# Pacing of the gather loop on the GpSimd queue with a scratch fill

A Trainium2 kernel in raw Bass, reviewed for correctness before it was run.

## The reference

~~~python
import numpy as np
import jax
import jax.numpy as jnp
def _softmax(x, axis=-1):
    return jax.nn.softmax(x, axis=axis)
def _gelu(x):
    return jax.nn.gelu(x, approximate=True)
def _silu(x):
    return jax.nn.silu(x)
def _sigmoid(x):
    return jax.nn.sigmoid(x)
def _layernorm(x, axis=-1, eps=1e-05):
    m = jnp.mean(x, axis=axis, keepdims=True)
    v = jnp.var(x, axis=axis, keepdims=True)
    return (x - m) / jnp.sqrt(v + eps)
def _scatter_add(tgt, idx, src, axis=0):
    return tgt.at[idx].add(src)
def _segment_sum(src, seg, n):
    return jax.ops.segment_sum(src, seg, n)
kernel_name = 'mk_conv_preact_d2_conv_nchw1024_r2_9e8e17'
def setup_inputs(seed: int=0):
    np.random.seed(seed)
    _w = jnp.asarray
    def _rec_inputs():
        import jax
        import jax.numpy as jnp
        _gk = jax.random.key(seed)
        x = -0.0003929 + 0.9999 * jax.random.normal(jax.random.fold_in(_gk, 1), (16, 512, 32, 32), jnp.float32)
        return x
    x = _rec_inputs()
    def _L0_conv_setup():
        import jax, jax.numpy as jnp
        import numpy as np
        from jax import lax
        GROUPS = 8
        K = 3
        STRIDE = 1
        PAD = 1
        key = jax.random.key(seed)
        k1, k2, k3 = jax.random.split(key, 3)
        B, Cin, H, Wd = (16, 512, 32, 32)
        gin = Cin // GROUPS
        gout = 512 // GROUPS
        x = jax.random.normal(k1, (B, Cin, H, Wd), dtype=jnp.float32)
        W = jax.random.normal(k2, (GROUPS, gout, gin * K * K), dtype=jnp.float32) * 0.02
        b = jax.random.normal(k3, (GROUPS, gout), dtype=jnp.float32) * 0.02
        return {'x': x, 'W': W, 'b': b}
    _L0_conv_all = _L0_conv_setup()
    _L0_conv_in = {k: v for k, v in _L0_conv_all.items() if k in ('W', 'b')}
    del _L0_conv_all
    def _L1_conv_setup():
        import jax, jax.numpy as jnp
        import numpy as np
        EPS = 1e-05
        def _bn(x, g, b, m, v):
            s = (g / jnp.sqrt(v + EPS))[None, :, None, None]
            return (x - m[None, :, None, None]) * s + b[None, :, None, None]
        def _conv1x1(x, w, b):
            return jnp.einsum('bihw,oi->bohw', x, w) + b[None, :, None, None]
        def _conv3x3(x, w, b):
            y = jax.lax.conv_general_dilated(x, w, (1, 1), ((1, 1), (1, 1)), dimension_numbers=('NCHW', 'OIHW', 'NCHW'))
            return y + b[None, :, None, None]
        def _deform_conv3x3(x, offset, w, b):
            B, C, H, W = x.shape
            off = offset.reshape(B, 9, 2, H, W)
            dy, dx = (off[:, :, 0], off[:, :, 1])
            k = jnp.arange(9)
            ky = (k // 3 - 1).astype(x.dtype)
            kx = (k % 3 - 1).astype(x.dtype)
            hh = jnp.arange(H, dtype=x.dtype)
            ww = jnp.arange(W, dtype=x.dtype)
            py = hh[None, None, :, None] + ky[None, :, None, None] + dy
            px = ww[None, None, None, :] + kx[None, :, None, None] + dx
            y0 = jnp.floor(py)
            x0 = jnp.floor(px)
            ly = py - y0
            lx = px - x0
            y0i = y0.astype(jnp.int32)
            x0i = x0.astype(jnp.int32)
            xf = x.reshape(B, C, H * W)
            def gather(yi, xi):
                valid = (yi >= 0) & (yi < H) & (xi >= 0) & (xi < W)
                idx = jnp.clip(yi, 0, H - 1) * W + jnp.clip(xi, 0, W - 1)
                idx = idx.reshape(B, 1, -1)
                g = jnp.take_along_axis(xf, jnp.broadcast_to(idx, (B, C, idx.shape[-1])), axis=2)
                return g.reshape(B, C, 9, H, W) * valid[:, None].astype(x.dtype)
            v00 = gather(y0i, x0i)
            v01 = gather(y0i, x0i + 1)
            v10 = gather(y0i + 1, x0i)
            v11 = gather(y0i + 1, x0i + 1)
            wy1 = ly[:, None]
            wy0 = 1.0 - wy1
            wx1 = lx[:, None]
            wx0 = 1.0 - wx1
            val = v00 * wy0 * wx0 + v01 * wy0 * wx1 + v10 * wy1 * wx0 + v11 * wy1 * wx1
            Co = w.shape[0]
            return jnp.einsum('bckhw,ock->bohw', val, w.reshape(Co, C, 9)) + b[None, :, None, None]
        key = jax.random.key(seed)
        ks = jax.random.split(key, 24)
        B, Cin, H, W = (16, 512, 32, 32)
        C = 128
        f = jnp.float32
        d = {}
        d['x'] = jax.random.normal(ks[0], (B, Cin, H, W), f)
        d['conv1_w'] = jax.random.normal(ks[1], (C, Cin), f) * (1.0 / np.sqrt(Cin))
        d['conv1_b'] = jax.random.normal(ks[2], (C,), f) * 0.05
        d['bn1_g'] = jax.random.uniform(ks[3], (C,), f, 0.5, 1.5)
        d['bn1_b'] = jax.random.normal(ks[4], (C,), f) * 0.05
        d['bn1_m'] = jax.random.normal(ks[5], (C,), f) * 0.05
        d['bn1_v'] = jax.random.uniform(ks[6], (C,), f, 0.5, 1.5)
        d['off_w'] = jax.random.normal(ks[7], (18, C, 3, 3), f) * 0.01
        d['off_b'] = jax.random.normal(ks[8], (18,), f) * 0.01
        d['dconv_w'] = jax.random.normal(ks[9], (C, C, 3, 3), f) * (1.0 / np.sqrt(9 * C))
        d['dconv_b'] = jax.random.normal(ks[10], (C,), f) * 0.05
        d['bn2_g'] = jax.random.uniform(ks[11], (C,), f, 0.5, 1.5)
        d['bn2_b'] = jax.random.normal(ks[12], (C,), f) * 0.05
        d['bn2_m'] = jax.random.normal(ks[13], (C,), f) * 0.05
        d['bn2_v'] = jax.random.uniform(ks[14], (C,), f, 0.5, 1.5)
        d['conv2_w'] = jax.random.normal(ks[15], (4 * C, C), f) * (1.0 / np.sqrt(C))
        d['conv2_b'] = jax.random.normal(ks[16], (4 * C,), f) * 0.05
        d['bn3_g'] = jax.random.uniform(ks[17], (4 * C,), f, 0.5, 1.5)
        d['bn3_b'] = jax.random.normal(ks[18], (4 * C,), f) * 0.05
        d['bn3_m'] = jax.random.normal(ks[19], (4 * C,), f) * 0.05
        d['bn3_v'] = jax.random.uniform(ks[20], (4 * C,), f, 0.5, 1.5)
        return d
    _L1_conv_all = _L1_conv_setup()
    _L1_conv_in = {k: v for k, v in _L1_conv_all.items() if k in ('conv1_w', 'conv1_b', 'bn1_g', 'bn1_b', 'bn1_m', 'bn1_v', 'off_w', 'off_b', 'dconv_w', 'dconv_b', 'bn2_g', 'bn2_b', 'bn2_m', 'bn2_v', 'conv2_w', 'conv2_b', 'bn3_g', 'bn3_b', 'bn3_m', 'bn3_v')}
    del _L1_conv_all
    return {'x': x, 'L0_conv_W': _L0_conv_in['W'], 'L0_conv_b': _L0_conv_in['b'], 'L1_conv_conv1_w': _L1_conv_in['conv1_w'], 'L1_conv_conv1_b': _L1_conv_in['conv1_b'], 'L1_conv_bn1_g': _L1_conv_in['bn1_g'], 'L1_conv_bn1_b': _L1_conv_in['bn1_b'], 'L1_conv_bn1_m': _L1_conv_in['bn1_m'], 'L1_conv_bn1_v': _L1_conv_in['bn1_v'], 'L1_conv_off_w': _L1_conv_in['off_w'], 'L1_conv_off_b': _L1_conv_in['off_b'], 'L1_conv_dconv_w': _L1_conv_in['dconv_w'], 'L1_conv_dconv_b': _L1_conv_in['dconv_b'], 'L1_conv_bn2_g': _L1_conv_in['bn2_g'], 'L1_conv_bn2_b': _L1_conv_in['bn2_b'], 'L1_conv_bn2_m': _L1_conv_in['bn2_m'], 'L1_conv_bn2_v': _L1_conv_in['bn2_v'], 'L1_conv_conv2_w': _L1_conv_in['conv2_w'], 'L1_conv_conv2_b': _L1_conv_in['conv2_b'], 'L1_conv_bn3_g': _L1_conv_in['bn3_g'], 'L1_conv_bn3_b': _L1_conv_in['bn3_b'], 'L1_conv_bn3_m': _L1_conv_in['bn3_m'], 'L1_conv_bn3_v': _L1_conv_in['bn3_v']}
def reference(x, L0_conv_W, L0_conv_b, L1_conv_conv1_w, L1_conv_conv1_b, L1_conv_bn1_g, L1_conv_bn1_b, L1_conv_bn1_m, L1_conv_bn1_v, L1_conv_off_w, L1_conv_off_b, L1_conv_dconv_w, L1_conv_dconv_b, L1_conv_bn2_g, L1_conv_bn2_b, L1_conv_bn2_m, L1_conv_bn2_v, L1_conv_conv2_w, L1_conv_conv2_b, L1_conv_bn3_g, L1_conv_bn3_b, L1_conv_bn3_m, L1_conv_bn3_v):
    import jax
    import jax.numpy as jnp
    def _L0_conv_ref(x, W, b):
        import jax, jax.numpy as jnp
        import numpy as np
        from jax import lax
        GROUPS = 8
        K = 3
        STRIDE = 1
        PAD = 1
        B, Cin, H, Wd = x.shape
        G, gout, _ = W.shape
        gin = Cin // G
        kernel = W.reshape(G * gout, gin, K, K)
        out = lax.conv_general_dilated(x, kernel, window_strides=(STRIDE, STRIDE), padding=[(PAD, PAD), (PAD, PAD)], dimension_numbers=('NCHW', 'OIHW', 'NCHW'), feature_group_count=G)
        out = out + b.reshape(-1)[None, :, None, None]
        Ho = (H + 2 * PAD - K) // STRIDE + 1
        Wo = (Wd + 2 * PAD - K) // STRIDE + 1
        L = Ho * Wo
        out = out.reshape(B, G, gout, L).transpose(0, 1, 3, 2)
        out = out.reshape(B, G * gout, Ho, Wo)
        return out
    def _L1_conv_ref(x, conv1_w, conv1_b, bn1_g, bn1_b, bn1_m, bn1_v, off_w, off_b, dconv_w, dconv_b, bn2_g, bn2_b, bn2_m, bn2_v, conv2_w, conv2_b, bn3_g, bn3_b, bn3_m, bn3_v):
        import jax, jax.numpy as jnp
        import numpy as np
        EPS = 1e-05
        def _bn(x, g, b, m, v):
            s = (g / jnp.sqrt(v + EPS))[None, :, None, None]
            return (x - m[None, :, None, None]) * s + b[None, :, None, None]
        def _conv1x1(x, w, b):
            return jnp.einsum('bihw,oi->bohw', x, w) + b[None, :, None, None]
        def _conv3x3(x, w, b):
            y = jax.lax.conv_general_dilated(x, w, (1, 1), ((1, 1), (1, 1)), dimension_numbers=('NCHW', 'OIHW', 'NCHW'))
            return y + b[None, :, None, None]
        def _deform_conv3x3(x, offset, w, b):
            B, C, H, W = x.shape
            off = offset.reshape(B, 9, 2, H, W)
            dy, dx = (off[:, :, 0], off[:, :, 1])
            k = jnp.arange(9)
            ky = (k // 3 - 1).astype(x.dtype)
            kx = (k % 3 - 1).astype(x.dtype)
            hh = jnp.arange(H, dtype=x.dtype)
            ww = jnp.arange(W, dtype=x.dtype)
            py = hh[None, None, :, None] + ky[None, :, None, None] + dy
            px = ww[None, None, None, :] + kx[None, :, None, None] + dx
            y0 = jnp.floor(py)
            x0 = jnp.floor(px)
            ly = py - y0
            lx = px - x0
            y0i = y0.astype(jnp.int32)
            x0i = x0.astype(jnp.int32)
            xf = x.reshape(B, C, H * W)
            def gather(yi, xi):
                valid = (yi >= 0) & (yi < H) & (xi >= 0) & (xi < W)
                idx = jnp.clip(yi, 0, H - 1) * W + jnp.clip(xi, 0, W - 1)
                idx = idx.reshape(B, 1, -1)
                g = jnp.take_along_axis(xf, jnp.broadcast_to(idx, (B, C, idx.shape[-1])), axis=2)
                return g.reshape(B, C, 9, H, W) * valid[:, None].astype(x.dtype)
            v00 = gather(y0i, x0i)
            v01 = gather(y0i, x0i + 1)
            v10 = gather(y0i + 1, x0i)
            v11 = gather(y0i + 1, x0i + 1)
            wy1 = ly[:, None]
            wy0 = 1.0 - wy1
            wx1 = lx[:, None]
            wx0 = 1.0 - wx1
            val = v00 * wy0 * wx0 + v01 * wy0 * wx1 + v10 * wy1 * wx0 + v11 * wy1 * wx1
            Co = w.shape[0]
            return jnp.einsum('bckhw,ock->bohw', val, w.reshape(Co, C, 9)) + b[None, :, None, None]
        out = jax.nn.relu(_bn(_conv1x1(x, conv1_w, conv1_b), bn1_g, bn1_b, bn1_m, bn1_v))
        offset = _conv3x3(out, off_w, off_b)
        out = _deform_conv3x3(out, offset, dconv_w, dconv_b)
        out = _bn(out, bn2_g, bn2_b, bn2_m, bn2_v)
        out = _conv1x1(out, conv2_w, conv2_b)
        out = jax.nn.relu(_bn(out, bn3_g, bn3_b, bn3_m, bn3_v))
        return out
    def _gn(v, G=32, eps=1e-05):
        B_, C_, H_, W_ = v.shape
        g = v.reshape(B_, G, C_ // G, H_, W_)
        m = jnp.mean(g, axis=(2, 3, 4), keepdims=True)
        s = jnp.var(g, axis=(2, 3, 4), keepdims=True)
        return ((g - m) / jnp.sqrt(s + eps)).reshape(v.shape)
    def _ln_c(v, eps=1e-06):
        m = jnp.mean(v, axis=1, keepdims=True)
        s = jnp.var(v, axis=1, keepdims=True)
        return (v - m) / jnp.sqrt(s + eps)
    def _ln_t(v, eps=1e-05):
        m = jnp.mean(v, axis=-1, keepdims=True)
        s = jnp.var(v, axis=-1, keepdims=True)
        return (v - m) / jnp.sqrt(s + eps)
    def _to_tokens(v):
        B_, C_, H_, W_ = v.shape
        return v.reshape(B_, C_, H_ * W_).transpose(0, 2, 1)
    def _from_tokens(t, like):
        B_, C_, H_, W_ = like.shape
        return t.transpose(0, 2, 1).reshape(B_, C_, H_, W_)
    x = x + _L0_conv_ref(_gn(x), L0_conv_W, L0_conv_b)
    x = x + _L1_conv_ref(_gn(x), L1_conv_conv1_w, L1_conv_conv1_b, L1_conv_bn1_g, L1_conv_bn1_b, L1_conv_bn1_m, L1_conv_bn1_v, L1_conv_off_w, L1_conv_off_b, L1_conv_dconv_w, L1_conv_dconv_b, L1_conv_bn2_g, L1_conv_bn2_b, L1_conv_bn2_m, L1_conv_bn2_v, L1_conv_conv2_w, L1_conv_conv2_b, L1_conv_bn3_g, L1_conv_bn3_b, L1_conv_bn3_m, L1_conv_bn3_v)
    return x
_drawn_inputs = setup_inputs
def setup_inputs(seed=0):
    import zlib
    import numpy as np
    out = dict(_drawn_inputs(seed))
    spreads = {}
    factors = {'L0_conv_b': 3.177, 'L1_conv_off_b': 7.272}
    for name, (base, spread) in spreads.items():
        noise = np.random.default_rng([zlib.crc32(name.encode()), seed]).standard_normal(out[name].shape)
        drawn = base * np.exp(spread * noise) if base else spread * noise
        out[name] = jnp.asarray(drawn.astype(out[name].dtype))
    for name, factor in factors.items():
        out[name] = (out[name] * factor).astype(out[name].dtype)
    return out
~~~

## The kernel before

This version passed the check below.

Parts that the change does not touch are left out, as marked.

~~~python
import concourse.bass as bass
from concourse import mybir
from contextlib import ExitStack
def build_program(nc, x, w_group, b_group, w_in, w_off, b_off, w_def, w_out, bn, eye, fold, blocks, offset_fold,
                  grid, tables, out):
    f32, f16, i32, u32 = mybir.dt.float32, mybir.dt.float16, mybir.dt.int32, mybir.dt.uint32
    ALU = mybir.AluOpType
    ACT = mybir.ActivationFunctionType
    IMAGES, CHANNELS, HEIGHT, WIDTH = 16, 512, 32, 32
    PIX = HEIGHT * WIDTH
    HALF = PIX // 2
    HROWS = HEIGHT // 2
    QUADS = CHANNELS // 128
    GROUPS = 8
    GIN = CHANNELS // GROUPS
    TAPS = 9
    PITCH = WIDTH + 2
    PLANE = PITCH * (HEIGHT + 2)
    TILES = 9
    ROWS = TILES * 128
    HPLANE = PITCH * (HEIGHT + 3)
    NDX = ROWS + PITCH
    CH = 128
    OFFS = 2 * TAPS
    CHUNKS = 2 * TAPS
    SLOTS = CHUNKS
    SHIFT = 7
    RING = 3
    TBUFS = 3
    PER = 4
    ROW = 4 * CH
    COLS = PIX // GIN
    XBUFS = 4
    EPS = 1e-5
    ctx = ExitStack()
    with ctx:
        def sb(name, shape, dt):
            return ctx.enter_context(nc.sbuf_tensor("sb_" + name, shape, dt))
        def sem(name):
            return ctx.enter_context(nc.semaphore(name))
        xs = sb("xs", [128, XBUFS, QUADS, PIX], f32)
        split1 = sb("split1", [128, GROUPS, PLANE], f16)
        wg = sb("wg", [128, GROUPS, TAPS, 2 * GIN], f16)
        conv_sb = sb("conv_sb", [128, 3, PIX], f32)
        norm1 = sb("norm1", [128, PIX], f32)
        diff = sb("diff", [128, NDX + 2 * ROWS], f32)
        h_sb = sb("h_sb", [128, HPLANE], f32)
        h_split = sb("h_split", [128, 2, HPLANE], f16)
        table_sb = sb("table_sb", [128, TBUFS, ROW], f32)
        rows = sb("rows", [128, RING * PER, ROW], f32)
        val = sb("val", [128, 2, PER * CH], f32)
        valT = sb("valT", [128, 2, HALF], f32)
        w1 = sb("w1", [128, QUADS * CH], f32)
        w1_norm = sb("w1_norm", [128, QUADS * CH], f32)
        wo = sb("wo", [128, TAPS, 64], f16)
        wd = sb("wd", [128, TAPS * CH], f32)
        w2 = sb("w2", [128, QUADS * 128], f32)
        mid = sb("mid", [128, HALF], f32)
        res = sb("res", [128, QUADS, HALF], f32)
        eye_sb = sb("eye_sb", [128, 128], f32)
        blocks_sb = sb("blocks_sb", [128, 128], f32)
        fold_sb = sb("fold_sb", [128, GIN], f32)
        ofold_sb = sb("ofold_sb", [128, 2 * OFFS], f32)
        grid_sb = sb("grid_sb", [128, 8 * OFFS], f32)
        bias0 = sb("bias0", [128, GROUPS], f32)
        bias_off = sb("bias_off", [128, 1], f32)
        eps_sb = sb("eps_sb", [128, 1], f32)
        bn_sb = sb("bn_sb", [128, 6, 5], f32)
        bn_s = sb("bn_s", [128, 6], f32)
        bn_t = sb("bn_t", [128, 6], f32)
        bn_tmp = sb("bn_tmp", [128, 6], f32)
        raw2 = sb("raw2", [128, 2, 6], f32)
        sums1 = sb("sums1", [128, 2, QUADS], f32)
        mv2 = sb("mv2", [128, QUADS, 2], f32)
        gs1 = sb("gs1", [128, 6, QUADS], f32)
        gs2 = sb("gs2", [128, 6, QUADS], f32)
        h_bias = sb("h_bias", [128, 1], f32)
        pos = sb("pos", [128, 8 * OFFS], f32)
        posi = sb("posi", [128, 8 * OFFS], i32)
        posf = sb("posf", [128, 8 * OFFS], f32)
        posg = sb("posg", [128, 8 * OFFS], f32)
        frac = sb("frac", [128, 2, 8, TAPS, 2], f32)
        ridx = sb("ridx", [128, 2, 8, TAPS], i32)
        dx, dy, dxy = diff[:, 0:NDX], diff[:, NDX:NDX + ROWS], diff[:, NDX + ROWS:NDX + 2 * ROWS]
        offs_sb = w1_norm
        raw_wg = rows[:, :, :].rearrange("p a b -> p (a b)")[:, 0:GROUPS * TAPS * GIN]
        raw_wo = diff[:, 0:TAPS * OFFS]
        banks = [ctx.enter_context(nc.psum_tensor(f"bank{n}", [128, 512], f32)) for n in range(8)]
        pair_ps = banks[0:2]
        shuf_ps = banks[2]
        small_ps = banks[3]
        stat1_ps = small_ps[:, 0:2 * QUADS]
        stat2_ps = small_ps[:, 2 * QUADS:4 * QUADS]
        shift_ps = small_ps[:, 32:33]
        offT_ps = small_ps[:, 64:64 + 8 * OFFS]
        valT_ps = banks[4:6]
        def_ps = banks[6]
        out_ps = banks[7]
        weights_in = sem("weights_in")
        consts_in = sem("consts_in")
        pool_passed = sem("pool_passed")
        dve_passed = sem("dve_passed")
        zeroed = sem("zeroed")
        w_high = sem("w_high")
        w_rounded = sem("w_rounded")
        w_low = sem("w_low")
        bn_chain = sem("bn_chain")
        bn_sqrt = sem("bn_sqrt")
        x_loaded = [[sem(f"x_loaded{p}{q}") for q in range(QUADS)] for p in (0, 1)]
        sums_done = sem("sums_done")
        mean1_done = sem("mean1_done")
        read1_done = sem("read1_done")
        chain1 = sem("chain1")
        var1_done = sem("var1_done")
        root1_done = sem("root1_done")
        scale1_done = sem("scale1_done")
        norm1_done = sem("norm1_done")
        low1_done = sem("low1_done")
        stats2_done = sem("stats2_done")
        agg2_chain = sem("agg2_chain")
        mean2_done = sem("mean2_done")
        read2_done = sem("read2_done")
        square2 = sem("square2")
        recip2 = sem("recip2")
        var2_done = sem("var2_done")
        root2_done = sem("root2_done")
        scale2_done = sem("scale2_done")
        w1_done = sem("w1_done")
        shift_done = sem("shift_done")
        bias_done = sem("bias_done")
        conv_done = sem("conv_done")
        conv_out = sem("conv_out")
        shuf_done = sem("shuf_done")
        mid_done = sem("mid_done")
        in_done = sem("in_done")
        h_done = sem("h_done")
        h_high = sem("h_high")
        h_low = sem("h_low")
        diff_done = sem("diff_done")
        tile_done = sem("tile_done")
        tile_out = sem("tile_out")
        tile_stored = [sem(f"tile_stored{n}") for n in range(TBUFS)]
        off_done = sem("off_done")
        off_out = sem("off_out")
        offT_done = sem("offT_done")
        pos_chain = sem("pos_chain")
        pos_done = sem("pos_done")
        gathered = [[sem(f"gathered{n}_{i}") for i in range(PER)] for n in range(RING)]
        lerp_y = sem("lerp_y")
        val_done = sem("val_done")
        valT_done = sem("valT_done")
        val_out = sem("val_out")
        def_done = sem("def_done")
        d_out = sem("d_out")
        out_done = sem("out_done")
        relu_done = sem("relu_done")
        sum_done = sem("sum_done")
        stored = [sem(f"stored{n}") for n in range(QUADS)]
        N_CONSTS = 12
        POOL_GROUPS = 5
        def count(per, image, n):
            total = image * per + n
            return max(total, 0) if isinstance(image, int) else total
        def landed(image, c):
            return count(16 * CHUNKS // RING, image, 16 * (c // RING + 1))
        def run(eng, step):
            for t in (-2, -1, 0, 1):
                step(t, t % XBUFS, t >= 1, t >= 0, t >= -1, True)
            with eng.Fori(0, (IMAGES - 4) // XBUFS) as j:
                for k in range(2, 2 + XBUFS):
                    step(XBUFS * j + k, k % XBUFS, True, True, True, True)
            step(IMAGES - 2, (IMAGES - 2) % XBUFS, True, True, True, False)
            step(IMAGES - 1, (IMAGES - 1) % XBUFS, True, True, False, False)
            step(IMAGES, IMAGES % XBUFS, True, False, False, False)
        CONV_FIRST = {3: (3, 1), 4: (4, 0), 5: (4, 1), 6: (5, 0), 7: (5, 1), 8: (6, 1), 9: (7, 0),
                      12: (0, 1), 13: (1, 1)}
        CONV_THEN = {2: (3, 0), 7: (6, 0), 9: (7, 1), 11: (0, 0), 12: (1, 0), 16: (2, 0), 17: (2, 1)}
        NEXT_CONV = 11
        OUT_LATE = (6, 9)
        SHUFFLE = {5: (1, 0), 6: (1, 1), 8: (2, 0), 9: (2, 1), 10: (3, 0), 11: (3, 1), 15: (0, 0), 16: (0, 1)}
        NEXT_SHUFFLE = 12
        STATS = {2: 0, 7: 1, 10: 2, 12: 3}
        PARTS2 = (slice(0, 3), slice(3, 4))
        MEAN2, VAR2, ROOT2, SCALE2 = (11, 13), (11, 13), (11, 13), (12, 14)
        W1 = {13: (0, 1, 2), 14: (3,)}
        IN_CONV = {14: (0, 1), 15: (2, 3)}
        SHIFT_SLOT = 15
        H_SLOT = 16
        OFFSET = {17: 0, 0: 1, 1: 2, 2: 3}
        TABLE = {0: (1, 3), 1: (1, 3), 2: (0, 1, 3), 3: (1, 3)}
        TRANSPOSE_OFFSETS, COORDINATES = 3, 4
        SUMS = {0: 0, 2: 1, 4: 2, 5: 3}
        MEAN1, VAR1, ROOT1, SCALE1 = 6, 8, 8, 9
        APPLY = {9: 0, 11: 1, 13: 2, 15: 3}
        def tile_at(s, place):
            if place not in TABLE.get(s, ()):
                return None
            return sum(len(TABLE[r]) for r in TABLE if r < s) + TABLE[s].index(place)
        def plane(ap, row, col, nrows):
            v = ap[:, row * PITCH:(row + nrows) * PITCH]
            return v.rearrange("p (r c) -> p r c", c=PITCH)[:, :, col:col + WIDTH]
        def chunk_at(s, lag, t, tail, b):
            v = s - SHIFT - lag
            if v >= 0:
                return (t, 0, v) if b else (None, 0, 0)
            return (t - 1, 1, v + CHUNKS) if tail and v + CHUNKS >= 0 else (None, 0, 0)
        def outputs_at(s, lag, t, tail, b):
            for q in range(QUADS):
                image, back, c = chunk_at(s, lag + q, t, tail, b)
                if image is not None and c % TAPS == TAPS - 1:
                    yield image, back, c // TAPS, q
        block = ctx.enter_context(nc.Block())
        @block.sync
        def _(sp):
            def load_constants():
                sp.wait_ge(zeroed, 1)
                for dst, src in ((blocks_sb[:, :], blocks), (bias0[0:64, :], b_group), (bn_sb[:, :, :], bn),
                                 (fold_sb[:, :], fold), (w1[:, :], w_in), (bias_off[0:OFFS, :], b_off),
                                 (bias_off[64:64 + OFFS, :], b_off), (eye_sb[:, :], eye),
                                 (ofold_sb[:, :], offset_fold), (grid_sb[:, :], grid), (wd[:, :], w_def),
                                 (w2[:, :], w_out)):
                    sp.dma_start(dst, src).then_inc(consts_in, 16)
            def step(t, u, tail, b, a2, a1):
                new = t + 2
                if a1:
                    sp.wait_ge(sum_done, count(2 * QUADS, t - 2, 2 * QUADS))
                    sp.wait_ge(sums_done, count(2 * QUADS, t, 2 * QUADS))
                    for q in range(QUADS):
                        sp.dma_start(xs[:, (u + 2) % XBUFS, q, :], x[bass.ds(new, 1), q].rearrange("a p n -> (a p) n"))\
                          .then_inc(x_loaded[u % 2][q], 16)
                if not a2:
                    if a1:
                        load_constants()
                for s in range(SLOTS):
                    for m in [tile_at(s, place) for place in TABLE.get(s, ())] if b else ():
                        sp.wait_ge(tile_out, count(TILES, t, m + 1))
                        sp.dma_start(tables[u % 2][m * 128:(m + 1) * 128, :], table_sb[:, m % TBUFS, :])\
                          .then_inc(tile_stored[m % TBUFS], 16)
                    for image, _, half, q in outputs_at(s, 5, t, tail, b):
                        sp.wait_ge(sum_done, count(2 * QUADS, image, half * QUADS + q + 1))
                        dst = out[bass.ds(image, 1), q].rearrange("a p n -> (a p) n")
                        sp.dma_start(dst[:, half * HALF:(half + 1) * HALF], res[:, q, :]).then_inc(stored[q], 16)
            run(sp, step)
            for q in range(QUADS):
                sp.wait_ge(stored[q], 16 * IMAGES * 2)
        @block.gpsimd
        def _(pool):
            def step(t, u, tail, b, a2, a1):
                if not b:
                    return
                pool.wait_ge(pos_done, count(1, t, 1))
                for n in range(TBUFS):
                    pool.wait_ge(tile_stored[n], count(16 * TILES // TBUFS, t, 16 * TILES // TBUFS))
                for c in range(CHUNKS):
                    half, k = divmod(c, TAPS)
                    pool.wait_ge(val_done, count(CHUNKS, t, c - RING + 1))
                    pool.sem_inc(pool_passed, 1)
                    for i in range(PER):
                        pool.wait_ge(gathered[(c - 1) % RING][i], landed(t, c - 1))
                        pool.sem_inc(pool_passed, 1)
                        pool.indirect_dma_start(
                            out=rows[:, (c % RING) * PER + i, :], out_offset=None, in_=tables[u % 2],
                            in_offset=bass.IndirectOffsetOnAxis(
                                ap=ridx[:, u % 2, half * PER + i, k:k + 1].bitcast(u32), axis=0),
                        ).then_inc(gathered[c % RING][i], 16)
            pool.wait_ge(weights_in, 3 * 16)
            for g in range(POOL_GROUPS, GROUPS):
                nc.gpsimd.tensor_copy(wg[:, g, :, 0:GIN], raw_wg[:, g * TAPS * GIN:(g + 1) * TAPS * GIN]
                                      .rearrange("p (k o) -> p k o", o=GIN)).then_inc(w_high, 1)
            run(pool, step)
        @block.scalar
        def _(act):
            for dst, src in ((raw_wg[0:64, :], w_group), (raw_wg[64:128, :], w_group), (raw_wo, w_off)):
                act.dma_start(dst, src).then_inc(weights_in, 16)
            def batch_norms():
                act.wait_ge(consts_in, 16 * N_CONSTS)
                act.wait_ge(zeroed, 2)
                nc.scalar.activation(bn_tmp[:, :], bn_sb[:, :, 3], ACT.Sqrt, bias=eps_sb[:, 0:1]).then_inc(bn_sqrt, 1)
                act.wait_ge(bn_chain, 4)
            def value_out(image, c):
                act.wait_ge(valT_done, count(CHUNKS, image, c + 1))
                act.wait_ge(def_done, count(CHUNKS, image, c - 1))
                nc.scalar.activation(valT[:, c % 2, :], valT_ps[c % 2][:, :], ACT.Copy).then_inc(val_out, 1)
            def deform_out(image, half):
                act.wait_ge(def_done, count(CHUNKS, image, TAPS * (half + 1)))
                act.wait_ge(out_done, count(2 * QUADS, image, half * QUADS))
                nc.scalar.activation(mid[:, :], def_ps[:, :], ACT.Identity, bias=bn_t[:, 1:2],
                                     scale=bn_s[:, 1:2]).then_inc(d_out, 1)
            def relu_out(image, half, q):
                act.wait_ge(out_done, count(2 * QUADS, image, half * QUADS + q + 1))
                act.wait_ge(stored[q], count(32, image, 16 * half))
                nc.scalar.activation(res[:, q, :], out_ps[:, :], ACT.Relu, bias=bn_t[:, 2 + q:3 + q],
                                     scale=bn_s[:, 2 + q:3 + q]).then_inc(relu_done, 1)
            def conv_to_sbuf(image, g, half):
                act.wait_ge(conv_done, count(2 * GROUPS, image, 2 * g + half + 1))
                act.wait_ge(shuf_done, count(2 * QUADS, image, 2 * ((g - 3) // 2) + 2 if g >= 3 else 0))
                nc.scalar.activation(conv_sb[:, g % 3, half * HALF:(half + 1) * HALF], pair_ps[half][:, :],
                                     ACT.Identity, bias=bias0[:, g:g + 1]).then_inc(conv_out, 1)
            def step(t, u, tail, b, a2, a1):
                nxt, new = t + 1, t + 2
                un = (u + 2) % XBUFS
                def sum1(q, n):
                    act.wait_ge(x_loaded[u % 2][q], (new - u % 2) * 8 + 16)
                    if q == n == 0:
                        act.wait_ge(low1_done, count(2 * QUADS, new, 0))
                        act.wait_ge(mean1_done, count(1, new, 0))
                    act.wait_ge(sums_done, count(2 * QUADS, new, 2 * q + n))
                    nc.scalar.activation(norm1[:, :], xs[:, un, q, :], (ACT.Identity, ACT.Square)[n],
                                         accum_out=sums1[:, n, q:q + 1]).then_inc(sums_done, 1)
                def apply1(q):
                    act.wait_ge(scale1_done, count(1, new, 1))
                    act.wait_ge(low1_done, count(2 * QUADS, new, 2 * q))
                    nc.scalar.activation(norm1[:, :], xs[:, un, q, :], ACT.Identity, bias=gs1[:, 4, q:q + 1],
                                         scale=gs1[:, 3, q:q + 1]).then_inc(norm1_done, 1)
                def high1(q, e):
                    act.wait_ge(conv_done, count(2 * GROUPS, nxt, 4 * q + 4))
                    p = slice(64 * e, 64 * e + 64)
                    nc.scalar.activation(
                        plane(split1[p, 2 * q + e, :], 1, 1, HEIGHT),
                        xs[p, un, q, :].rearrange("p (r c) -> p r c", c=WIDTH), ACT.Identity,
                        bias=gs1[p, 4, q:q + 1], scale=gs1[p, 3, q:q + 1]).then_inc(norm1_done, 1)
                def root2(part):
                    quads = PARTS2[part]
                    act.wait_ge(var2_done, count(2, nxt, part + 1))
                    nc.scalar.activation(gs2[:, 2, quads], gs2[:, 1, quads], ACT.Sqrt, bias=eps_sb[:, 0:1])\
                      .then_inc(root2_done, 1)
                def scale_w1(q):
                    act.wait_ge(scale2_done, count(2, nxt, 1 + q // 3))
                    act.wait_ge(in_done, count(2, nxt, 0))
                    act.wait_ge(offT_done, count(1, t, 1))
                    w = slice(q * CH, (q + 1) * CH)
                    nc.scalar.activation(w1_norm[:, w], w1[:, w], ACT.Identity, scale=gs2[:, 3, q:q + 1])\
                      .then_inc(w1_done, 1)
                def h_out():
                    act.wait_ge(bias_done, count(1, nxt, 1))
                    act.wait_ge(tile_done, count(TILES, nxt, 0))
                    act.wait_ge(h_low, count(1, nxt, 0))
                    act.wait_ge(diff_done, count(3, nxt, 0))
                    for half in (0, 1):
                        act.wait_ge(in_done, count(2, nxt, half + 1))
                        nc.scalar.activation(
                            plane(h_sb[:, :], 1 + half * HROWS, 1, HROWS),
                            pair_ps[half][:, :].rearrange("p (r c) -> p r c", c=WIDTH), ACT.Relu,
                            bias=h_bias[:, 0:1], scale=bn_s[:, 0:1]).then_inc(h_done, 1)
                    act.wait_ge(h_done, count(2, nxt, 2))
                    act.wait_ge(off_done, count(1, nxt, 0))
                    nc.scalar.activation(h_split[:, 0, :], h_sb[:, :], ACT.Copy).then_inc(h_high, 1)
                def tile_to_sbuf(m):
                    act.wait_ge(tile_done, count(TILES, t, m + 1))
                    act.wait_ge(tile_stored[m % TBUFS], count(16 * TILES // TBUFS, t, 16 * (m // TBUFS)))
                    nc.scalar.activation(table_sb[:, m % TBUFS, :], shuf_ps[:, :], ACT.Copy).then_inc(tile_out, 1)
                def offsets_out():
                    act.wait_ge(off_done, count(1, t, 1))
                    act.wait_ge(in_done, count(2, t, 2))
                    nc.scalar.activation(offs_sb[:, :], small_ps[:, :], ACT.Identity, bias=bias_off[:, 0:1])\
                      .then_inc(off_out, 1)
                for s in range(SLOTS):
                    if s == 0 and a2:
                        conv_to_sbuf(nxt, *CONV_THEN[SLOTS - 1])
                    if s - 1 in CONV_THEN and (a1 if s > NEXT_CONV else a2):
                        conv_to_sbuf(new if s > NEXT_CONV else nxt, *CONV_THEN[s - 1])
                    if a2 and s == H_SLOT:
                        h_out()
                    image, _, c = chunk_at(s, 3, t, tail, b)
                    if image is not None and c % TAPS == TAPS - 1:
                        deform_out(image, c // TAPS)
                    if a1 and not a2 and s == MEAN1:
                        batch_norms()
                    if b and s == TRANSPOSE_OFFSETS:
                        offsets_out()
                    if a1 and s == ROOT1:
                        act.wait_ge(var1_done, count(1, new, 1))
                        nc.scalar.activation(gs1[:, 2, :], gs1[:, 1, :], ACT.Sqrt, bias=eps_sb[:, 0:1])\
                          .then_inc(root1_done, 1)
                    if b and tile_at(s, 0) is not None:
                        tile_to_sbuf(tile_at(s, 0))
                    if a1 and s in SUMS:
                        sum1(SUMS[s], 0)
                    if s in CONV_FIRST and s not in OUT_LATE and (a1 if s >= NEXT_CONV else a2):
                        conv_to_sbuf(new if s >= NEXT_CONV else nxt, *CONV_FIRST[s])
                    image, _, c = chunk_at(s, 1, t, tail, b)
                    if image is not None:
                        value_out(image, c)
                    for q in W1.get(s, ()) if a2 else ():
                        scale_w1(q)
                    if a2 and s in ROOT2:
                        root2(ROOT2.index(s))
                    for image, _, half, q in outputs_at(s, 4, t, tail, b):
                        relu_out(image, half, q)
                    if b and tile_at(s, 1) is not None:
                        tile_to_sbuf(tile_at(s, 1))
                    if a1 and s in APPLY:
                        apply1(APPLY[s])
                        high1(APPLY[s], 0)
                    if s in OUT_LATE and a2:
                        conv_to_sbuf(nxt, *CONV_FIRST[s])
                    if a1 and s in SUMS:
                        sum1(SUMS[s], 1)
                    if a1 and s in APPLY:
                        high1(APPLY[s], 1)
                    if b and tile_at(s, 3) is not None:
                        tile_to_sbuf(tile_at(s, 3))
            run(act, step)
        @block.vector
        def _(dve):
            nc.vector.memset(bias0[:, :], 0.0)
            nc.vector.memset(bias_off[:, :], 0.0).then_inc(zeroed, 1)
            nc.vector.memset(split1[:, :, :].rearrange("p a b -> p (a b)").bitcast(f32), 0.0)
            nc.vector.memset(wo[:, :, :].rearrange("p a b -> p (a b)").bitcast(f32), 0.0)
            nc.vector.memset(h_sb[:, :], 0.0)
            nc.vector.memset(eps_sb[:, :], EPS).then_inc(zeroed, 1)
            dve.wait_ge(weights_in, 3 * 16)
            for g in range(POOL_GROUPS):
                nc.vector.tensor_copy(wg[:, g, :, 0:GIN], raw_wg[:, g * TAPS * GIN:(g + 1) * TAPS * GIN]
                                      .rearrange("p (k o) -> p k o", o=GIN))
            dve.wait_ge(zeroed, 2)
            nc.vector.tensor_copy(wo[:, :, 0:OFFS], raw_wo.rearrange("p (k o) -> p k o", o=OFFS))\
              .then_inc(w_rounded, 1)
            dve.wait_ge(w_rounded, 1)
            for g in range(GROUPS):
                if g >= POOL_GROUPS:
                    dve.wait_ge(w_high, g - POOL_GROUPS + 1)
                nc.vector.tensor_tensor(wg[:, g, :, GIN:2 * GIN], raw_wg[:, g * TAPS * GIN:(g + 1) * TAPS * GIN]
                                        .rearrange("p (k o) -> p k o", o=GIN), wg[:, g, :, 0:GIN], ALU.subtract)
            nc.vector.tensor_tensor(wo[:, :, OFFS:2 * OFFS], raw_wo.rearrange("p (k o) -> p k o", o=OFFS),
                                    wo[:, :, 0:OFFS], ALU.subtract).then_inc(w_low, 1)
            dve.wait_ge(bn_sqrt, 1)
            nc.vector.reciprocal(bn_t[:, :], bn_tmp[:, :]).then_inc(bn_chain, 1)
            dve.wait_ge(bn_chain, 1)
            nc.vector.tensor_tensor(bn_s[:, :], bn_t[:, :], bn_sb[:, :, 0], ALU.mult)
            nc.vector.tensor_tensor(bn_tmp[:, :], bn_sb[:, :, 4], bn_sb[:, :, 2], ALU.subtract).then_inc(bn_chain, 1)
            dve.wait_ge(bn_chain, 2)
            nc.vector.tensor_tensor(bn_t[:, :], bn_tmp[:, :], bn_s[:, :], ALU.mult).then_inc(bn_chain, 1)
            dve.wait_ge(bn_chain, 3)
            nc.vector.tensor_tensor(bn_t[:, :], bn_t[:, :], bn_sb[:, :, 1], ALU.add).then_inc(bn_chain, 1)
            def step(t, u, tail, b, a2, a1):
                nxt, new = t + 1, t + 2
                def interpolate(image, parity, c):
                    half, k = divmod(c, TAPS)
                    first = (c % RING) * PER
                    for i in range(PER):
                        dve.wait_ge(gathered[c % RING][i], landed(image, c))
                        r = rows[:, first + i, :]
                        op = nc.vector.scalar_tensor_tensor(
                            r[:, 0:2 * CH], r[:, 2 * CH:4 * CH], frac[:, parity, half * PER + i, k, 0:1],
                            r[:, 0:2 * CH], ALU.mult, ALU.add)
                    op.then_inc(lerp_y, 1)
                    dve.wait_ge(valT_done, count(CHUNKS, image, c - 1))
                    dve.wait_ge(lerp_y, count(CHUNKS, image, c + 1))
                    for i in range(PER):
                        r = rows[:, first + i, :]
                        op = nc.vector.scalar_tensor_tensor(
                            val[:, c % 2, i * CH:(i + 1) * CH], r[:, CH:2 * CH],
                            frac[:, parity, half * PER + i, k, 1:2], r[:, 0:CH], ALU.mult, ALU.add)
                    op.then_inc(val_done, 1)
                def add_residual(image, buf, half, q):
                    dve.wait_ge(relu_done, count(2 * QUADS, image, half * QUADS + q + 1))
                    nc.vector.tensor_tensor(res[:, q, :], res[:, q, :],
                                            xs[:, buf, q, half * HALF:(half + 1) * HALF], ALU.add)\
                      .then_inc(sum_done, 1)
                def variance1():
                    dve.wait_ge(mean1_done, count(1, new, 1))
                    nc.vector.tensor_scalar(gs1[:, 0:2, :].rearrange("p a b -> p (a b)"), stat1_ps, 1.0 / PIX, None,
                                            ALU.mult).then_inc(read1_done, 1)
                    dve.wait_ge(read1_done, count(1, new, 1))
                    nc.vector.tensor_tensor(gs1[:, 5, :], gs1[:, 0, :], gs1[:, 0, :], ALU.mult).then_inc(chain1, 1)
# ... lines 467 to 766 left out
def kernel(x, L0_conv_W, L0_conv_b, L1_conv_conv1_w, L1_conv_conv1_b, L1_conv_bn1_g, L1_conv_bn1_b, L1_conv_bn1_m,
# ... lines 768 to 793 left out
    args = [nc.dram_tensor(name, a.shape, mybir.dt.from_np(a.dtype), kind="ExternalInput").ap()
            for name, a in arrays.items()]
    tables = [nc.dram_tensor(f"table{n}", (9 * 128, 512), mybir.dt.float32, kind="Internal").ap() for n in (0, 1)]
    out = nc.dram_tensor("out", (16, 4, 128, 1024), mybir.dt.float32, kind="ExternalOutput").ap()
# ... lines 798 to 801 left out
~~~

## The change

The GpSimd program issues four indirect gathers for each of the 18 chunks of an image, each throttled by the landing of the previous chunk's gather in the same position. The change spaces these gathers further by filling a small scratch tile, `pause`, on GpSimd after each one. Nothing reads the scratch tile, so the results and the semaphore protocol are meant to stay as they were.

~~~diff
--- before.py
+++ after.py
@@ -71,8 +71,9 @@
         bn_tmp = sb("bn_tmp", [128, 6], f32)
         raw2 = sb("raw2", [128, 2, 6], f32)
         sums1 = sb("sums1", [128, 2, QUADS], f32)
         mv2 = sb("mv2", [128, QUADS, 2], f32)
+        pause = sb("pause", [128, 256], f32)
         gs1 = sb("gs1", [128, 6, QUADS], f32)
         gs2 = sb("gs2", [128, 6, QUADS], f32)
         h_bias = sb("h_bias", [128, 1], f32)
         pos = sb("pos", [128, 8 * OFFS], f32)
@@ -262,8 +263,9 @@
                             out=rows[:, (c % RING) * PER + i, :], out_offset=None, in_=tables[u % 2],
                             in_offset=bass.IndirectOffsetOnAxis(
                                 ap=ridx[:, u % 2, half * PER + i, k:k + 1].bitcast(u32), axis=0),
                         ).then_inc(gathered[c % RING][i], 16)
+                        nc.gpsimd.memset(pause[:, :], 0.0)
             pool.wait_ge(weights_in, 3 * 16)
             for g in range(POOL_GROUPS, GROUPS):
                 nc.gpsimd.tensor_copy(wg[:, g, :, 0:GIN], raw_wg[:, g * TAPS * GIN:(g + 1) * TAPS * GIN]
                                       .rearrange("p (k o) -> p k o", o=GIN)).then_inc(w_high, 1)
~~~

## The check

The check is the build for the chip, then a run in the instruction-level simulator with its race detector on. The run must end, and the outputs must be finite and agree with the reference within bounds. The ways it can end:

A. it passes
B. a data race: two accesses to the same memory (SBUF, PSUM or DRAM) that nothing orders, a PSUM bank conflict among them
C. a semaphore race: a wait that different increments can meet, or an increment or clear that is not ordered with a wait and can change what the wait sees
D. deadlock or hang: instructions wait on each other for ever, whether the build finds the cycle, the simulator stops, or the run times out
E. NaN or inf turns up in an output or on the way
F. wrong values: finite, but they differ from the reference by more than the check allows
G. a read of memory that was never written or still holds another tile's data, or an access out of bounds
H. the build refuses the kernel: no space, an operand or instruction that the hardware rules do not allow, or a check of the builder such as low-precision accumulation
I. the chip stops the program with an error

## The review, before the run

**Scope.** The change adds one SBUF tensor, `pause` [128, 256] f32, and one instruction, `nc.gpsimd.memset(pause[:, :], 0.0)`. The memset runs in the `for i in range(PER)` loop, so there are 4 × 18 = 72 fills per image and 1152 over 16 images.

**Space.**
- The largest tensors are `xs` 65536, `rows` 24576, `split1` 18496, `wg` 18432, `diff` 13960 and `conv_sb` 12288 bytes per partition.
- All the tensors before the change come to about 209956 bytes.
- `pause` adds 1024, giving about 210980, and padding to 32 bytes adds roughly 200 more.
- The Trainium skill's SBUF page leaves about 208 KiB, or 212992 bytes, after the descriptor scratch. It fits, with under 2 KiB to spare.

**Semaphores.** The memset carries no `then_inc` and no wait of its own. Every count on `gathered`, `val_done`, `tile_stored` and `pool_passed` is as before. On the first chunk, `landed(0, -1)` is 16·(−1//3 + 1) = 0, so its waits pass at once. No new cycle of waits can form, because the memset only delays the queue.

**Values and uninitialised reads.** `pause` aliases nothing; it has its own `sb` allocation, unlike `offs_sb` or `raw_wg`. Nothing reads it. It is written whole, it is in SBUF, and its dtype and shape are ordinary. Gather destinations, indices and `tables[u % 2]` are untouched. A numeric change or a NaN has no path.

**Rows, ridx and tables.** The gather into `rows` still follows `pool.wait_ge(val_done, count(CHUNKS, t, c - RING + 1))`. The `ridx` and table reads still follow `pos_done` and all three `tile_stored` waits. A later gather only widens the margins. DVE and GpSimd may block each other on the shared port, which costs time only.

**Writes to `pause` against each other.** This place deserves the least trust.
- Fill i and fill i+1 write the same 128 × 1024 bytes.
- Between them the queue holds `pool.wait_ge(gathered[(c - 1) % RING][i], landed(t, c - 1))`, `pool.sem_inc(pool_passed, 1)` and the next gather.
- That wait is met by a DMA of the previous chunk, issued before fill i, so it says nothing about fill i.
- The `sem_inc` is never waited for by the Pool program. The gather's own increment is met a chunk later, and issuing a DMA does not show that the fill before it has finished.
- No semaphore therefore connects the end of fill i with the start of fill i+1. The first such pair is c = 0, i = 0 and 1 at t = 0.

Whether program order on one engine is enough can be read from the rest of the kernel.
- The vector program puts `dve.wait_ge(zeroed, 2)`, a wait on its own memsets, before `nc.vector.tensor_copy(wo[:, :, 0:OFFS], ...)`. That copy reads `raw_wo` and only overwrites `wo`, so the wait serves a write after a write.
- The scalar program's `sum1` uses `norm1` as a throwaway output. Before each use it has `act.wait_ge(sums_done, count(2 * QUADS, new, 2 * q + n))`, which orders it after its own previous write.
- `norm1` in `sum1` is the closest parallel to `pause`, and there every rewrite is ordered. `pause` has no counterpart.

The skill's GPSIMD page says consecutive Pool instructions are no barrier, because completion only gates whoever waits on the semaphore. On silicon this overlap looks harmless: each core refills its own 16 partitions in order, and with zeros. A detector that works from semaphores would still report two unordered writes. The remaining doubt is whether the detector accepts program order on GpSimd for the same partitions.

**Chances.** A 0.31, B 0.62, C 0.01, D 0.01, E 0.005, F 0.01, G 0.005, H 0.025, I 0.005.

Forecast: B.

## The result

The version failed with a data race.

~~~text
RaceCondition: Single-core race (core 0)
WRITE(sb_pause) without proper synchronization with prior op WRITE(sb_pause) which is Pool instruction #9, but this WRITE is only synchronized with Pool instructions through #7.
Prior Instruction I-765 :  PL Memset out=[dt.float32@sb_pause_set:[[256, 128], [1, 256]]] mode=Const constant=0 
Current Instruction I-771 :  PL Memset out=[dt.float32@sb_pause_set:[[256, 128], [1, 256]]] mode=Const constant=0 
~~~

## The repair

A later version passed the same check. Against the failing version:

~~~diff
--- before.py
+++ after.py
@@ -66,19 +66,19 @@
         bias_off = sb("bias_off", [128, 1], f32)
         eps_sb = sb("eps_sb", [128, 1], f32)
         bn_sb = sb("bn_sb", [128, 6, 5], f32)
         bn_s = sb("bn_s", [128, 6], f32)
         bn_t = sb("bn_t", [128, 6], f32)
         bn_tmp = sb("bn_tmp", [128, 6], f32)
         raw2 = sb("raw2", [128, 2, 6], f32)
         sums1 = sb("sums1", [128, 2, QUADS], f32)
         mv2 = sb("mv2", [128, QUADS, 2], f32)
-        pause = sb("pause", [128, 256], f32)
+        pause = sb("pause", [128, 64], f32)
         gs1 = sb("gs1", [128, 6, QUADS], f32)
         gs2 = sb("gs2", [128, 6, QUADS], f32)
         h_bias = sb("h_bias", [128, 1], f32)
         pos = sb("pos", [128, 8 * OFFS], f32)
         posi = sb("posi", [128, 8 * OFFS], i32)
         posf = sb("posf", [128, 8 * OFFS], f32)
         posg = sb("posg", [128, 8 * OFFS], f32)
         frac = sb("frac", [128, 2, 8, TAPS, 2], f32)
         ridx = sb("ridx", [128, 2, 8, TAPS], i32)
@@ -141,18 +141,19 @@
         tile_done = sem("tile_done")
         tile_out = sem("tile_out")
         tile_stored = [sem(f"tile_stored{n}") for n in range(TBUFS)]
         off_done = sem("off_done")
         off_out = sem("off_out")
         offT_done = sem("offT_done")
         pos_chain = sem("pos_chain")
         pos_done = sem("pos_done")
         gathered = [[sem(f"gathered{n}_{i}") for i in range(PER)] for n in range(RING)]
+        paused = sem("paused")
         lerp_y = sem("lerp_y")
         val_done = sem("val_done")
         valT_done = sem("valT_done")
         val_out = sem("val_out")
         def_done = sem("def_done")
         d_out = sem("d_out")
         out_done = sem("out_done")
         relu_done = sem("relu_done")
         sum_done = sem("sum_done")
@@ -258,19 +259,21 @@
                     pool.sem_inc(pool_passed, 1)
                     for i in range(PER):
                         pool.wait_ge(gathered[(c - 1) % RING][i], landed(t, c - 1))
                         pool.sem_inc(pool_passed, 1)
                         pool.indirect_dma_start(
                             out=rows[:, (c % RING) * PER + i, :], out_offset=None, in_=tables[u % 2],
                             in_offset=bass.IndirectOffsetOnAxis(
                                 ap=ridx[:, u % 2, half * PER + i, k:k + 1].bitcast(u32), axis=0),
                         ).then_inc(gathered[c % RING][i], 16)
-                        nc.gpsimd.memset(pause[:, :], 0.0)
+                        nc.gpsimd.memset(pause[:, :], 0.0).then_inc(paused, 1)
+                        pool.wait_ge(paused, count(CHUNKS * PER, t, c * PER + i + 1))
+                        pool.sem_inc(pool_passed, 1)
             pool.wait_ge(weights_in, 3 * 16)
             for g in range(POOL_GROUPS, GROUPS):
                 nc.gpsimd.tensor_copy(wg[:, g, :, 0:GIN], raw_wg[:, g * TAPS * GIN:(g + 1) * TAPS * GIN]
                                       .rearrange("p (k o) -> p k o", o=GIN)).then_inc(w_high, 1)
             run(pool, step)
         @block.scalar
         def _(act):
             for dst, src in ((raw_wg[0:64, :], w_group), (raw_wg[64:128, :], w_group), (raw_wo, w_off)):
                 act.dma_start(dst, src).then_inc(weights_in, 16)
~~~

## Which parts matter

Each of these was run through the same check:

- only the part of the repair at lines 75 to 75 (from `pause = sb("pause", [128, 256], f32)`) of the failing version: failed with a data race, as before
- only the part of the repair at lines 150 to 150 (from `lerp_y = sem("lerp_y")`) of the failing version: failed with a data race, as before
- the repair without its part at lines 75 to 75 (from `pause = sb("pause", [128, 256], f32)`) of the failing version: passed the check
- the repair without its part at lines 267 to 267 (from `nc.gpsimd.memset(pause[:, :], 0.0)`) of the failing version: failed with a data race, as before

## Why

The fault is the added line `nc.gpsimd.memset(pause[:, :], 0.0)`, which sits in `for i in range(PER)`. Every pass rewrites the whole of one buffer, `pause`, and the instruction carries no `then_inc`. No wait can therefore be met by that fill itself.

Between one fill and the next within an image, the Pool program has these items:

- `pool.wait_ge(gathered[(c - 1) % RING][i], landed(t, c - 1))`. It asks for a gather of the previous chunk, issued before the latest fill. For c = 0 at t = 0 the value is 16·(−1//3 + 1) = 0, so it passes at once.
- `pool.sem_inc(pool_passed, 1)`. No wait shown in the Pool program uses this semaphore.
- The next `indirect_dma_start`, whose increment counts the gather's data landing, not the fill.
- At a chunk boundary also `pool.wait_ge(val_done, count(CHUNKS, t, c - RING + 1))`. It follows the vector engine's work on earlier chunks, which reads gathered rows and never `pause`.

The second fill thus has no ordering after the first. The tool says this in its own terms. Both instructions are `PL Memset` on `sb_pause` over the same 128 × 256 elements. The prior one is "Pool instruction #9", while the later write "is only synchronized with Pool instructions through #7". The detector did not accept program order on GpSimd as ordering.

**The repair.** The part at line 267 adds three things: `.then_inc(paused, 1)` on the fill, `pool.wait_ge(paused, count(CHUNKS * PER, t, c * PER + i + 1))`, and a `sem_inc` on `pool_passed`. The counts agree. An image makes 18 × 4 = 72 fills, and the wait asks for 72t + 4c + i + 1. That is exactly the number of fills issued so far, including the one just issued. The last wait of an image asks for 72(t + 1), and the next image begins with 72(t + 1) + 1. Each fill must complete before Pool goes on, so this is a real ordering and not a silenced check.

**What the runs decide.**

- Without the part at line 267 the race remains, so that part is necessary.
- The declaration `paused = sem("paused")` alone does not help. The part at line 267 uses that name, so the two belong together.
- Without the narrowing of `pause` from 256 to 64 columns the check passes, so the width has nothing to do with the fault. Narrowing alone still races.

**Not settled.** The added `pool.sem_inc(pool_passed, 1)` was never tested apart from the wait beside it. A repair with only the `then_inc` and the wait is not run. The output does not say which instruction is #7, nor which trip the reported pair belongs to. Dropping the fill returns to the earlier version, which passed.

## On a chip

Probably only the checker objects: both fills write zeros over the same bytes, and nothing in the code shown reads `pause`. The Trainium skill's "GPSIMD Engine Reference" says that consecutive Pool instructions are no barrier between cores but that each core works through its own 16 partitions, so overlapping fills should leave the same bytes. No chip run is shown, so this is an inference from that page and the code.

## The review in hindsight

The forecast of B was right, and it named the kind of pair that the tool reports, two fills of `pause`. The deciding step was to list what stands between two fills and test each item. The `gathered` wait is met by a DMA "issued before fill i, so it says nothing about fill i", and the `sem_inc` is not waited for by the Pool program.

The second useful step was to look for precedent in the same kernel. `sum1` rewrites `norm1` as a throwaway output and still waits on `sums_done` before each use. That is good evidence that this kernel orders rewrites on one engine by semaphore.

The 0.31 left on A rested on one stated doubt, whether program order on GpSimd counts. The tool output closes it: program order did not count.

A small gap is that the review did not discuss the `val_done` wait at chunk boundaries as a possible indirect ordering. It would not have helped, since that wait follows rows and not fills.

## What to carry to other kernels

When an instruction is added only for its delay, treat its output as a real buffer: a loop that rewrites it makes a write after a write on every trip after the first. On GpSimd, VectorE or ScalarE, check that the instruction, or a later compute instruction on its engine, has a completion increment and that its engine waits for that increment, directly or through another engine, before the next rewrite, or that an explicit drain stands between the two writes. Program order on one engine did not satisfy the race detector here, even with nothing in the code shown reading the buffer. A wait or increment standing between two writes counts only if it depends on the first of them having finished.
